# Layer-norm stages of the last phase fused and renumbered, with the direct K-stack stores of the projection phase regrouped

A Trainium2 kernel in raw Bass, reviewed for correctness before it was run.

## The reference

~~~python
import numpy as np
import jax
import jax.numpy as jnp
def _softmax(x, axis=-1):
    return jax.nn.softmax(x, axis=axis)
def _gelu(x):
    return jax.nn.gelu(x, approximate=True)
def _silu(x):
    return jax.nn.silu(x)
def _sigmoid(x):
    return jax.nn.sigmoid(x)
def _layernorm(x, axis=-1, eps=1e-05):
    m = jnp.mean(x, axis=axis, keepdims=True)
    v = jnp.var(x, axis=axis, keepdims=True)
    return (x - m) / jnp.sqrt(v + eps)
def _scatter_add(tgt, idx, src, axis=0):
    return tgt.at[idx].add(src)
def _segment_sum(src, seg, n):
    return jax.ops.segment_sum(src, seg, n)
kernel_name = 'mk_adj_seq_d1_adj_r2_db3cd1'
def setup_inputs(seed: int=0):
    np.random.seed(seed)
    _w = jnp.asarray
    def _rec_inputs():
        import jax
        import jax.numpy as jnp
        _gk = jax.random.key(seed)
        x = -0.0005207 + 1.001 * jax.random.normal(jax.random.fold_in(_gk, 1), (4096, 256), jnp.float32)
        _a = jax.random.bernoulli(jax.random.fold_in(_gk, 2), 0.00195312, (4096, 4096))
        adj = _a.astype(jnp.int32)
        return (x, adj)
    x, adj = _rec_inputs()
    def _L0_gnn_setup():
        import jax, jax.numpy as jnp
        import numpy as np
        D_MODEL = 256
        N_HEADS = 8
        D_K = D_MODEL // N_HEADS
        D_FF = 1024
        N = 2048
        EPS = 1e-05
        def _layer_norm(x, g, b):
            mu = jnp.mean(x, axis=-1, keepdims=True)
            var = jnp.mean(jnp.square(x - mu), axis=-1, keepdims=True)
            return (x - mu) * jax.lax.rsqrt(var + EPS) * g + b
        key = jax.random.key(seed)
        ks = jax.random.split(key, 16)
        s = 1.0 / np.sqrt(D_MODEL)
        sf = 1.0 / np.sqrt(D_FF)
        inp = {'h': jax.random.normal(ks[0], (N, D_MODEL), dtype=jnp.float32), 'adj': jax.random.randint(ks[1], (N, N), 0, 2, dtype=jnp.int32), 'Wq': jax.random.uniform(ks[2], (D_MODEL, D_MODEL), jnp.float32, -s, s), 'bq': jnp.zeros((D_MODEL,), jnp.float32), 'Wk': jax.random.uniform(ks[3], (D_MODEL, D_MODEL), jnp.float32, -s, s), 'bk': jnp.zeros((D_MODEL,), jnp.float32), 'Wv': jax.random.uniform(ks[4], (D_MODEL, D_MODEL), jnp.float32, -s, s), 'bv': jnp.zeros((D_MODEL,), jnp.float32), 'Wo': jax.random.uniform(ks[5], (D_MODEL, D_MODEL), jnp.float32, -s, s), 'bo': jnp.zeros((D_MODEL,), jnp.float32), 'W1': jax.random.uniform(ks[6], (D_FF, D_MODEL), jnp.float32, -s, s), 'b1': jnp.zeros((D_FF,), jnp.float32), 'W2': jax.random.uniform(ks[7], (D_MODEL, D_FF), jnp.float32, -sf, sf), 'b2': jnp.zeros((D_MODEL,), jnp.float32), 'ln1_g': jnp.ones((D_MODEL,), jnp.float32), 'ln1_b': jnp.zeros((D_MODEL,), jnp.float32), 'ln2_g': jnp.ones((D_MODEL,), jnp.float32), 'ln2_b': jnp.zeros((D_MODEL,), jnp.float32)}
        return inp
    _L0_gnn_all = _L0_gnn_setup()
    _L0_gnn_in = {k: v for k, v in _L0_gnn_all.items() if k in ('Wq', 'bq', 'Wk', 'bk', 'Wv', 'bv', 'Wo', 'bo', 'W1', 'b1', 'W2', 'b2', 'ln1_g', 'ln1_b', 'ln2_g', 'ln2_b')}
    del _L0_gnn_all
    return {'x': x, 'adj': adj, 'L0_gnn_Wq': _L0_gnn_in['Wq'], 'L0_gnn_bq': _L0_gnn_in['bq'], 'L0_gnn_Wk': _L0_gnn_in['Wk'], 'L0_gnn_bk': _L0_gnn_in['bk'], 'L0_gnn_Wv': _L0_gnn_in['Wv'], 'L0_gnn_bv': _L0_gnn_in['bv'], 'L0_gnn_Wo': _L0_gnn_in['Wo'], 'L0_gnn_bo': _L0_gnn_in['bo'], 'L0_gnn_W1': _L0_gnn_in['W1'], 'L0_gnn_b1': _L0_gnn_in['b1'], 'L0_gnn_W2': _L0_gnn_in['W2'], 'L0_gnn_b2': _L0_gnn_in['b2'], 'L0_gnn_ln1_g': _L0_gnn_in['ln1_g'], 'L0_gnn_ln1_b': _L0_gnn_in['ln1_b'], 'L0_gnn_ln2_g': _L0_gnn_in['ln2_g'], 'L0_gnn_ln2_b': _L0_gnn_in['ln2_b']}
def reference(x, adj, L0_gnn_Wq, L0_gnn_bq, L0_gnn_Wk, L0_gnn_bk, L0_gnn_Wv, L0_gnn_bv, L0_gnn_Wo, L0_gnn_bo, L0_gnn_W1, L0_gnn_b1, L0_gnn_W2, L0_gnn_b2, L0_gnn_ln1_g, L0_gnn_ln1_b, L0_gnn_ln2_g, L0_gnn_ln2_b):
    import jax
    import jax.numpy as jnp
    def _L0_gnn_ref(h, adj, Wq, bq, Wk, bk, Wv, bv, Wo, bo, W1, b1, W2, b2, ln1_g, ln1_b, ln2_g, ln2_b):
        import jax, jax.numpy as jnp
        import numpy as np
        D_MODEL = 256
        N_HEADS = 8
        D_K = D_MODEL // N_HEADS
        D_FF = 1024
        N = 2048
        EPS = 1e-05
        def _layer_norm(x, g, b):
            mu = jnp.mean(x, axis=-1, keepdims=True)
            var = jnp.mean(jnp.square(x - mu), axis=-1, keepdims=True)
            return (x - mu) * jax.lax.rsqrt(var + EPS) * g + b
        n = h.shape[0]
        mask = adj.astype(jnp.float32) + jnp.eye(n, dtype=jnp.float32)
        q = (h @ Wq.T + bq).reshape(n, N_HEADS, D_K)
        k = (h @ Wk.T + bk).reshape(n, N_HEADS, D_K)
        v = (h @ Wv.T + bv).reshape(n, N_HEADS, D_K)
        scores = jnp.einsum('nhd,mhd->hnm', q, k) / jnp.sqrt(jnp.float32(D_K))
        scores = jnp.where(mask[None, :, :] == 0, jnp.float32(-1000000000.0), scores)
        attn = jax.nn.softmax(scores, axis=-1)
        ctx = jnp.einsum('hnm,mhd->nhd', attn, v).reshape(n, D_MODEL)
        attn_out = ctx @ Wo.T + bo
        h1 = _layer_norm(h + attn_out, ln1_g, ln1_b)
        ff = jax.nn.relu(h1 @ W1.T + b1) @ W2.T + b2
        h2 = _layer_norm(h1 + ff, ln2_g, ln2_b)
        return h2
    x = _L0_gnn_ref(x, adj, L0_gnn_Wq, L0_gnn_bq, L0_gnn_Wk, L0_gnn_bk, L0_gnn_Wv, L0_gnn_bv, L0_gnn_Wo, L0_gnn_bo, L0_gnn_W1, L0_gnn_b1, L0_gnn_W2, L0_gnn_b2, L0_gnn_ln1_g, L0_gnn_ln1_b, L0_gnn_ln2_g, L0_gnn_ln2_b)
    return x
_drawn_inputs = setup_inputs
def setup_inputs(seed=0):
    import zlib
    import numpy as np
    out = dict(_drawn_inputs(seed))
    spreads = {'L0_gnn_bq': (0.0, 0.8),
     'L0_gnn_bk': (0.0, 0.8),
     'L0_gnn_bv': (0.0, 0.1),
     'L0_gnn_bo': (0.0, 0.1),
     'L0_gnn_b1': (0.0, 0.1),
     'L0_gnn_b2': (0.0, 0.1),
     'L0_gnn_ln1_g': (1.0, 0.2),
     'L0_gnn_ln1_b': (0.0, 0.1),
     'L0_gnn_ln2_g': (1.0, 0.2),
     'L0_gnn_ln2_b': (0.0, 0.1)}
    factors = {}
    for name, (base, spread) in spreads.items():
        noise = np.random.default_rng([zlib.crc32(name.encode()), seed]).standard_normal(out[name].shape)
        drawn = base * np.exp(spread * noise) if base else spread * noise
        out[name] = jnp.asarray(drawn.astype(out[name].dtype))
    for name, factor in factors.items():
        out[name] = (out[name] * factor).astype(out[name].dtype)
    return out
~~~

## The kernel before

This version passed the check below.

Parts that the change does not touch are left out, as marked.

~~~python
import concourse.bass as bass
from concourse import mybir
from contextlib import ExitStack
def build_gnn_layer(nc, x, adj, Wq, bq, Wk, bk, Wv, bv, Wo, bo, W1, b1, W2, b2,
                    ln1_g, ln1_b, ln2_g, ln2_b, out):
    fp32, fp32r, bf16, i32 = (mybir.dt.float32, mybir.dt.float32r, mybir.dt.bfloat16, mybir.dt.int32)
    ALU, ACT, AX = mybir.AluOpType, mybir.ActivationFunctionType, mybir.AxisListType
    ds = bass.ds
    N, D = x.shape
    FF = W1.shape[0]
    P = 128
    BANK = 512
    HEADS, DK = 8, 32
    GROUP = P // DK
    GROUPS = HEADS // GROUP
    STACK = 4
    K_HALF = (0, 1, 0, 1)
    Q_HALF = (0, 0, 1, 1)
    KB = D // P
    FB = FF // P
    TILES = N // P
    SUB = BANK // P
    BLOCKS = N // BANK
    SCALE = float(DK) ** -0.5
    MASKED = -1.0e9 / SCALE
    LOWEST = -3.0e38
    CHUNKS = N // BANK
    CONV = BANK
    CONVS = N // CONV
    PAIRED = 2
    EARLY = 2 * PAIRED
    STEP_CHUNKS = PAIRED * CHUNKS
    EPS = 1e-5
    k_halves = nc.dram_tensor("k_halves", (2, D, N), fp32, kind="Internal").ap()
    q_halves = nc.dram_tensor("q_halves", (2, D, N), fp32, kind="Internal").ap()
    v_late = nc.dram_tensor("v_late", (N, P), fp32, kind="Internal").ap()
    ctx_dram = nc.dram_tensor("ctx_rows", (N, D), fp32, kind="Internal").ap()
# ... lines 38 to 44 left out
    def allocators(stack):
        def sb(name, shape, dt=fp32):
            return stack.enter_context(nc.sbuf_tensor(name, shape, dt))
        def bank(name):
            return stack.enter_context(nc.psum_tensor(name, [P, BANK], fp32))
        def sem(name):
            return stack.enter_context(nc.semaphore(name))
# ... lines 52 to 55 left out
    with whole:
# ... lines 57 to 102 left out
        def convert_tile(pool, counts, g, tg, buf, after_part=None):
# ... lines 104 to 113 left out
            nc.gpsimd.tensor_scalar(mask_diag[:, :], adj_diag[:, :], 0.0, MASKED, ALU.is_equal,
                                    ALU.mult).then_inc(diag_step, 1)
            if looped:
                wait_then_add(pool, diag_step, step_next, 3)
# ... lines 118 to 122 left out
            for c in range(CONVS):
# ... lines 124 to 131 left out
                nc.gpsimd.tensor_scalar(mask[buf][:, c * CONV:(c + 1) * CONV], adj_part[c % 2][:, :],
                                        0.0, MASKED, ALU.is_equal, ALU.mult).then_inc(adj_used, 1)
                if after_part:
                    after_part(c)
# ... lines 136 to 142 left out
        with ExitStack() as stage:
# ... lines 144 to 176 left out
            PAIRS = BLOCKS // 2
            STORES = 3
            DIRECT = STACK * GROUP
            ORDER = ((1, 2, 3, 0), (0, 1, 2, 3))
            def half(par, o, which):
                if o == 0:
                    return direct[:, which, par * BANK:(par + 1) * BANK]
                return halves[par][o - 1][:, which, :]
            def pairwise(eng, pair):
                pair(0)
# ... lines 187 to 229 left out
            def _(sp):
                def load_x(b, par):
                    sp.dma_start(x_rows[par][:, :, :], token_block(x, b)).then_inc(x_in[par], 16)
                for rows, w in zip(w_rows, (Wk, Wq, Wv)):
                    sp.dma_start(rows[:, :, :], w.rearrange("(f p) d -> p f d", p=P)).then_inc(w_in, 16)
                load_x(0, 0)
                with nc.allow_non_contiguous_dma(reason="two columns of biases"):
                    sp.dma_start(bias_k[:, :], bk.rearrange("(f p) -> p f", p=P)).then_inc(bias_in, 16)
                    sp.dma_start(bias_q[:, :], bq.rearrange("(f p) -> p f", p=P)).then_inc(bias_in, 16)
                for s in range(2):
                    sp.dma_start(bias_v[:, s, :], bv.partition_broadcast(P)).then_inc(bias_in, 16)
                load_x(1, 1)
                low_next = expected(sp)
                def pair(i, last):
                    plain = isinstance(i, int)
                    for par in range(2):
                        if not last:
                            sp.wait_ge(x_turned, 4 * i + 2 * par + 2)
                            load_x(2 * i + 2 + par, par)
                        for nth, o in enumerate(ORDER[par]):
                            if par == 0 and o == 0:
                                continue
                            step = 2 if par == 0 and nth == 2 else 1
                            if plain:
                                sp.wait_ge(low_ready, 8 * i + 4 * par + nth + 1)
                            elif o <= 2:
                                wait_then_add(sp, low_ready, low_next, step)
                            else:
                                sp.wait_ge(low_ready, low_next)
                            if o > 0:
                                dst, g = (k_halves, q_halves)[o // KB], o % KB
                                sp.dma_start(
                                    dst[:, g * P:(g + 1) * P, ds((2 * i + par) * BANK, BANK)].rearrange("r p n -> p r n"),
                                    halves[par][o - 1][:, :, :].bitcast(fp32)).then_inc(halves_stored[par], 16)
                            if not plain and o > 2:
                                sp.reg_alu(low_next, low_next, step, ALU.add)
                            if par == 1:
                                r = nth
                                for h in range(GROUP):
                                    sp.dma_start(
                                        k_stack[h][r * DK:(r + 1) * DK, ds(2 * i * BANK, 2 * BANK)].bitcast(fp32),
                                        direct[h * DK:(h + 1) * DK, K_HALF[r], :].bitcast(fp32)
                                    ).then_inc(direct_stored, 16)
                pair(0, False)
                sp.wait_ge(halves_stored[0], 16 * STORES)
                for tile in range(EARLY):
                    load_q(sp, 0, tile, tile)
                sp.reg_mov(low_next, 8 + 1)
                with sp.Fori(1, PAIRS - 1) as i:
                    pair(i, False)
                pair(PAIRS - 1, True)
                sp.wait_ge(v_ready, 2 * BLOCKS)
                store_v(sp, BLOCKS - 1).then_inc(last_v_stored, 16)
                sp.wait_ge(last_v_stored, 16)
                sp.wait_ge(direct_stored, 16 * DIRECT * PAIRS)
                for par in range(2):
                    sp.wait_ge(halves_stored[par], PAIRS * STORES * 16)
            @block.tensor
            def _(pe):
                pe.wait_ge(ident_ready, 1)
                pe.wait_ge(w_in, 48)
                for w in range(3):
                    if w == 2:
                        pe.wait_ge(w_copied, 1)
                    for c in range(KB):
                        for f in range(KB):
                            last = nc.tensor.transpose(w_ps[w % 2][:, c * D + f * P:c * D + (f + 1) * P],
                                                       w_rows[w][:, f, c * P:(c + 1) * P], ident[:, :])
# ... lines 298 to 307 left out
                def pair(i):
                    for par in range(2):
                        pe.wait_ge(x_copied, 4 * i + 2 * par + 2)
                        for nth, o in enumerate(ORDER[par]):
                            w, f = o // KB, o % KB
                            n = 8 * i + 4 * par + nth
                            wait_reused(pe, low_ready, n - 1)
                            for c in range(KB):
                                last = nc.tensor.matmul(qk_ps[nth % 2][:, :], w_cols[w][:, c, f * P:(f + 1) * P],
                                                        x_cols[par][:, c, :], start=(c == 0), stop=(c == KB - 1))
                            last.then_inc(qk_done, 1)
# ... lines 319 to 337 left out
            def _(act):
# ... lines 339 to 343 left out
                def pair(i):
                    for par in range(2):
                        wait_reused(act, v_done, 4 * i + 2 * par - 2)
                        for c in range(KB):
                            act.wait_ge(x_turned, 4 * i + 2 * par + c + 1)
                            nc.scalar.activation(x_cols[par][:, c, :], x_ps[c][:, :], ACT.Copy).then_inc(x_copied, 1)
                        for nth, o in enumerate(ORDER[par]):
                            wait_stored(act, i, par, o)
                            bias = (bias_k, bias_q)[o // KB]
                            act.wait_ge(qk_done, 8 * i + 4 * par + nth + 1)
                            nc.scalar.activation(half(par, o, 0), qk_ps[nth % 2][:, :], ACT.Identity,
                                                 bias=bias[:, o % KB:o % KB + 1]).then_inc(high_ready, 1)
                pairwise(act, pair)
            @block.vector
            def _(dve):
                dve.wait_ge(bias_in, 64)
                def pair(i):
                    for par in range(2):
                        for nth, o in enumerate(ORDER[par]):
                            wait_stored(dve, i, par, o)
                            bias = (bias_k, bias_q)[o // KB]
                            dve.wait_ge(high_ready, 8 * i + 4 * par + nth + 1)
                            nc.vector.scalar_tensor_tensor(
                                out=half(par, o, 1), in0=qk_ps[nth % 2][:, :], scalar=bias[:, o % KB:o % KB + 1],
                                in1=half(par, o, 0).bitcast(fp32), op0=ALU.add,
                                op1=ALU.subtract).then_inc(low_ready, 1)
                        for k in range(2):
                            dve.wait_ge(v_done, 4 * i + 2 * par + k + 1)
# ... lines 372 to 378 left out
        with ExitStack() as stage:
            sb, bank, sem = allocators(stage)
            TURNS = 4
            UNITS = TILES * HEADS // PAIRED
            HALF_UNITS = UNITS // GROUPS
            STEPS = 2 * GROUP
            FILL = 2
            BEHIND = 2
# ... lines 387 to 442 left out
            def _(sp):
                def load_k(g, h):
                    sp.wait_ge(scored, STEP_CHUNKS * (g * HALF_UNITS - GROUP + h + 1))
                    rows = ds((g * GROUP + h) * DK, DK)
                    for r in range(STACK):
                        sp.dma_start(k_stack[h][r * DK:(r + 1) * DK, :].bitcast(fp32),
                                     k_halves[K_HALF[r], rows, :]).then_inc(k_in[h], 16)
                def load_v(g, c):
                    sp.wait_ge(weighed, CHUNKS * (g * HALF_UNITS - 1) + c + 1)
# ... lines 452 to 499 left out
                for k, a in row_names.items():
                    sp.dma_start(rows_of[k][:, :], a.partition_broadcast(P)).then_inc(rows_in, 16)
                sp.wait_ge(scored, STEP_CHUNKS * (UNITS - GROUP + 3))
                for par in range(2):
                    sp.dma_start(x_in_sb[par][:, :, :], token_block(x, par)).then_inc(xr_in[par], 16)
                with nc.allow_non_contiguous_dma(reason="eight columns of biases"):
                    sp.dma_start(b1_cols[:, :], b1.rearrange("(f p) -> p f", p=P)).then_inc(rows_in, 16)
# ... lines 507 to 517 left out
            def _(pe):
                def step(u, m, n):
                    h, pair_buf = m % GROUP, m // GROUP * PAIRED
                    for c in range(CHUNKS):
# ... lines 522 to 524 left out
                        if has(u, 0):
                            if c == 0 and n is not None and HALF_UNITS <= n < HALF_UNITS + GROUP:
                                pe.wait_ge(k_in[h], 16 * STACK)
                            for s in range(PAIRED):
                                if c == 0 and h == 0:
                                    pe.wait_ge(q_in[pair_buf + s], 8 * (u - m) + 16 * STACK)
                                if n is None or n >= FILL:
                                    pe.wait_ge(masked, STEP_CHUNKS * u + PAIRED * c + s - 1)
# ... lines 533 to 626 left out
            def _(dve):
# ... lines 628 to 631 left out
                def step(u, m, n):
                    h, pair_buf = m % GROUP, m // GROUP * PAIRED
                    for c in range(CHUNKS):
                        if has(u, 0):
                            if c == 0 and h == 0:
                                dve.wait_ge(mask_ready, pair_count(u - m, m // GROUP) * PAIRED)
                            for s in range(PAIRED):
# ... lines 639 to 643 left out
                                nc.vector.tensor_tensor_reduce(
                                    out=exps[m % 2][s][:, cols], in0=score_bank(n, c, s)[:, :],
                                    in1=mask[pair_buf + s][:, cols],
                                    scale=1.0, scalar=LOWEST, op0=ALU.add, op1=ALU.max,
                                    accum_out=part_max[:, m % 2, s, c:c + 1]).then_inc(masked, 1)
                        if c % 2 == 0 and has(u, 2):
                            copy_group(dve, nc.vector.tensor_copy, u - 2, n, c, 1).then_inc(dve_copied, 1)
                        if c == 0 and has(u, 2):
                            v, b = u - 2, m % 2
                            dve.wait_ge(exped, 4 * v + 4)
                            nc.vector.tensor_tensor(row_sum[:, b, :], half_sums[:, b, 0, :],
                                                    half_sums[:, b, 1, :], ALU.add).then_inc(sum_found, 1)
                        if c == 4 and has(u, 2):
                            v, b = u - 2, m % 2
                            dve.wait_ge(sum_found, v + 1)
                            nc.vector.reciprocal(inv_sum[:, b, :], row_sum[:, b, :]).then_inc(inv_ready, 1)
                        if c == BEHIND + 1 and has(u, 3):
                            v = u - 3
                            dve.wait_ge(weighed, CHUNKS * (v + 1))
                            if n is None or n > 3:
                                dve.wait_ge(folded, v)
                            nc.vector.tensor_copy(ctx_cols[:, :],
                                                  ctx_ps[(m - 3) % 2][:, 0:PAIRED * P]).then_inc(ctx_copied, 1)
                        if c == BEHIND + 3 and has(u, 3):
# ... lines 668 to 672 left out
                            for s in range(PAIRED):
                                last = nc.vector.tensor_scalar(
                                    ctx_rows[s][:, head * DK:(head + 1) * DK],
                                    ctx_ps[b][:, PAIRED * P + s * DK:PAIRED * P + (s + 1) * DK],
                                    inv_sum[:, b, s:s + 1], None, ALU.mult)
                            last.then_inc(normed, 1)
                    if has(u, 0):
                        b = m % 2
                        dve.wait_ge(masked, STEP_CHUNKS * u + STEP_CHUNKS)
                        nc.vector.reduce_max(row_max[:, b, :], part_max[:, b, :, :],
                                             AX.X).then_inc(max_found, 1)
                        dve.wait_ge(max_found, u + 1)
                        nc.vector.tensor_scalar(neg_max[:, b, :], row_max[:, b, :], -SCALE,
                                                None, ALU.mult).then_inc(max_ready, 1)
                def pair_count(first, second):
                    return first // GROUP + second + 1
                every_step(dve, step, lambda start: dve.reg_mov(scored_next, STEP_CHUNKS * start + 1))
        with ExitStack() as stage:
            sb, bank, sem = allocators(stage)
            wo_cols = sb("wo_cols", [P, KB, D])
            w1_cols = sb("w1_cols", [P, KB, FF])
            w2_cols = sb("w2_cols", [P, FB, D])
            ctx_t = sb("ctx_t", [P, KB, BANK])
            h1 = [sb(f"h1_{i}", [P, SUB, D]) for i in range(2)]
            h1_t = [sb(f"h1_t{i}", [P, KB, BANK]) for i in range(2)]
            hidden = sb("hidden", [P, FB, BANK])
            pre = [sb(f"pre{i}", [P, SUB, D]) for i in range(2)]
            stats = [sb(f"stats{i}", [P, SUB, 6]) for i in range(2)]
            mean_var = [sb(f"mean_var{i}", [P, SUB, 2]) for i in range(2)]
            var_eps = [sb(f"var_eps{i}", [P, SUB]) for i in range(2)]
            idle = sb("idle", [P, 1])
            std = [sb(f"std{i}", [P, SUB]) for i in range(2)]
            std_inv = [sb(f"std_inv{i}", [P, SUB]) for i in range(2)]
            newton = [sb(f"newton{i}", [P, SUB]) for i in range(2)]
            final = [sb(f"final{i}", [P, SUB, D]) for i in range(2)]
            turn_ps = [bank(f"c_turn_ps{i}") for i in range(2)]
            wo_ps = [bank(f"wo_ps{i}") for i in range(2)]
            up_ps = [bank(f"up_ps{i}") for i in range(2)]
            down_ps = [bank(f"down_ps{i}") for i in range(2)]
            wt_turned = sem("wt_turned")
            wt_copied = sem("wt_copied")
# ... lines 714 to 716 left out
            h1_copied = sem("h1_copied")
            wo_done = sem("wo_done")
            wo_read = sem("wo_read")
            h1_ready = sem("h1_ready")
            up_done = sem("up_done")
            up_read = sem("up_read")
            down_done = sem("down_done")
            down_read = sem("down_read")
            ln_step = sem("ln_step")
            std_ready = sem("std_ready")
            final_ready = sem("final_ready")
            out_stored = [sem(f"out_stored{i}") for i in range(2)]
            PAIRS = BLOCKS // 2
            other_banks = up_ps + down_ps
            block = stage.enter_context(nc.Block())
            @block.sync
            def _(sp):
                def load(b, par):
                    sp.wait_ge(wo_read, 2 * b - 2)
                    sp.dma_start(ctx_in_sb[par][:, :, :], token_block(ctx_dram, b)).then_inc(ctx_in[par], 16)
                    sp.dma_start(x_in_sb[par][:, :, :], token_block(x, b)).then_inc(xr_in[par], 16)
                def store(b, par):
                    sp.wait_ge(final_ready, b + 1)
                    sp.dma_start(token_block(out, b), final[par][:, :, :]).then_inc(out_stored[par], 16)
                with sp.Fori(0, PAIRS - 1) as i:
                    for par in range(2):
                        load(2 * i + 2 + par, par)
                        store(2 * i + par, par)
                for par in range(2):
                    store(BLOCKS - 2 + par, par)
                for par in range(2):
                    sp.wait_ge(out_stored[par], 16 * PAIRS)
            NORM = 2 + 16
            def ln1_before(b):
                return NORM * (2 * b - 1)
            def ln2_before(b, last_block):
                return NORM * (2 * b + (1 if last_block else 2))
            def blockwise(eng, step):
                for b in range(3):
                    step(b, b % 2, b == 0, False)
                with eng.Fori(0, (BLOCKS - 4) // 2) as i:
                    for j in range(2):
                        step(2 * i + 3 + j, (3 + j) % 2, False, False)
                step(BLOCKS - 1, 1, False, True)
            @block.tensor
            def _(pe):
                pe.wait_ge(wts_in, 48)
                def turn_pair(rows, f0, bank):
                    for c in range(KB):
                        for f in range(2):
                            last = nc.tensor.transpose(bank[:, (2 * c + f) * P:(2 * c + f + 1) * P],
                                                       rows[:, f0 + f, c * P:(c + 1) * P], ident[:, :])
                    last.then_inc(wt_turned, 1)
                def turn_ctx(b, par, first):
                    pe.wait_ge(ctx_in[par], 8 * (b - par) + 16)
                    for c in range(KB):
                        if not first:
                            pe.wait_ge(wo_read, 2 * b)
                        for s in range(SUB):
                            last = nc.tensor.transpose(wo_ps[c][:, s * P:(s + 1) * P],
                                                       ctx_in_sb[par][:, s, c * P:(c + 1) * P], ident[:, :])
                        last.then_inc(ctx_turned, 1)
                def project(b):
                    pe.wait_ge(ctx_copied, 2 * b + 2)
                    for k in range(2):
                        for s in range(2):
                            for c in range(KB):
                                last = nc.tensor.matmul(wo_ps[k][:, s * D:(s + 1) * D],
                                                        ctx_t[:, c, (2 * k + s) * P:(2 * k + s + 1) * P],
                                                        wo_cols[:, c, :], start=(c == 0), stop=(c == KB - 1))
                        last.then_inc(wo_done, 1)
                def turn_h1(b, par):
                    pe.wait_ge(h1_ready, b + 1)
                    for c in range(KB):
                        for s in range(SUB):
                            last = nc.tensor.transpose(turn_ps[c][:, s * P:(s + 1) * P],
                                                       h1[par][:, s, c * P:(c + 1) * P], ident[:, :])
                        last.then_inc(h1_turned, 1)
                def up(b, par, first):
# ... lines 796 to 803 left out
                def down(b, first):
                    pe.wait_ge(up_read, FB * b + FB)
                    for k in range(2):
                        if not first:
                            pe.wait_ge(down_read, 2 * b)
                        for s in range(2):
                            for m in range(FB):
                                last = nc.tensor.matmul(down_ps[k][:, s * D:(s + 1) * D],
                                                        hidden[:, m, (2 * k + s) * P:(2 * k + s + 1) * P],
                                                        w2_cols[:, m, :], start=(m == 0), stop=(m == FB - 1))
                        last.then_inc(down_done, 1)
                turn_pair(wo_rows, 0, turn_ps[0])
                turn_ctx(0, 0, True)
                pe.wait_ge(wt_copied, 1)
                project(0)
                for n, (f0, bank) in enumerate(zip(range(0, FB, 2), other_banks)):
                    turn_pair(w1_rows, f0, bank)
                for n, (m0, bank) in enumerate(zip(range(0, FB, 2), other_banks)):
                    pe.wait_ge(wt_copied, 1 + n + 1)
                    for m in range(2):
                        for f in range(KB):
                            last = nc.tensor.transpose(bank[:, (2 * m + f) * P:(2 * m + f + 1) * P],
                                                       w2_rows[:, f, (m0 + m) * P:(m0 + m + 1) * P], ident[:, :])
                    last.then_inc(wt_turned, 1)
# ... lines 828 to 842 left out
            def _(act):
                def copy_pair(n, cols, f0, bank):
                    act.wait_ge(wt_turned, n)
                    nc.scalar.activation(cols[:, :, f0 * P:(f0 + 2) * P],
                                         bank[:, :].rearrange("p (c n) -> p c n", c=KB),
                                         ACT.Copy).then_inc(wt_copied, 1)
                def ctx_copy(b, first):
                    for c in range(KB):
                        act.wait_ge(ctx_turned, 2 * b + c + 1)
                        if not first:
                            act.wait_ge(wo_done, 2 * b)
                        nc.scalar.activation(ctx_t[:, c, :], wo_ps[c][:, :], ACT.Copy).then_inc(ctx_copied, 1)
                def h1_copy(b, par, early):
                    for c in range(KB):
                        act.wait_ge(h1_turned, 2 * b + c + 1)
                        if not early:
                            act.wait_ge(up_done, FB * (b - 1))
                        nc.scalar.activation(h1_t[par][:, c, :], turn_ps[c][:, :], ACT.Copy).then_inc(h1_copied, 1)
                def root(w, before):
                    act.wait_ge(ln_step, before + 11)
                    nc.scalar.activation(std[w][:, :], var_eps[w][:, :], ACT.Sqrt).then_inc(std_ready, 1)
                copy_pair(1, wo_cols, 0, turn_ps[0])
                ctx_copy(0, True)
                act.wait_ge(rows_in, 16 * (len(row_names) + 1))
                for n, bank in enumerate(other_banks):
                    copy_pair(2 + n, w1_cols, 2 * n, bank)
                for n, bank in enumerate(other_banks):
                    act.wait_ge(wt_turned, 2 + len(other_banks) + n)
                    nc.scalar.activation(w2_cols[:, 2 * n:2 * n + 2, :],
                                         bank[:, :].rearrange("p (m n) -> p m n", m=2),
                                         ACT.Copy).then_inc(wt_copied, 1)
                ctx_copy(1, False)
                root(0, 0)
                h1_copy(0, 0, True)
                def step(b, par, first, last):
                    if not (first or last):
                        ctx_copy(b + 1, False)
                    for m in range(FB):
                        if m == 2 and not first:
                            root(1, ln2_before(b - 1, False))
                        act.wait_ge(up_done, FB * b + m + 1)
                        if not first:
                            act.wait_ge(down_done, 2 * b)
                        nc.scalar.activation(hidden[:, m, :], up_ps[m % 2][:, :], ACT.Relu,
                                             bias=b1_cols[:, m:m + 1]).then_inc(up_read, 1)
                    if not last:
                        root(0, ln1_before(b + 1))
                        h1_copy(b + 1, 1 - par, first)
                blockwise(act, step)
                root(1, ln2_before(BLOCKS - 1, True))
            @block.vector
            def _(dve):
                def norm(w, done, which, gain, shift, to, end):
                    for s in range(SUB):
                        nc.vector.bn_stats(stats[w][:, s, :], pre[w][:, s, :]).then_inc(ln_step, 1)
                    dve.wait_ge(ln_step, done + 4)
                    nc.vector.memset(idle[:, :], 0.0)
                    for s in range(SUB):
                        nc.vector.bn_aggr(mean_var[w][:, s, :], stats[w][:, s, :]).then_inc(ln_step, 1)
                    dve.wait_ge(ln_step, done + 8)
                    nc.vector.tensor_scalar(var_eps[w][:, :], mean_var[w][:, :, 1], EPS, None,
                                            ALU.add).then_inc(ln_step, 1)
                    dve.wait_ge(std_ready, which + 1)
                    nc.vector.reciprocal(std_inv[w][:, :], std[w][:, :]).then_inc(ln_step, 1)
                    dve.wait_ge(ln_step, done + 10)
                    nc.vector.tensor_tensor(newton[w][:, :], std_inv[w][:, :], std_inv[w][:, :],
                                            ALU.mult).then_inc(ln_step, 1)
                    dve.wait_ge(ln_step, done + 11)
                    nc.vector.tensor_tensor(newton[w][:, :], newton[w][:, :], var_eps[w][:, :],
                                            ALU.mult).then_inc(ln_step, 1)
                    dve.wait_ge(ln_step, done + 12)
                    nc.vector.tensor_scalar(newton[w][:, :], newton[w][:, :], -0.5, 1.5, ALU.mult,
                                            ALU.add).then_inc(ln_step, 1)
                    dve.wait_ge(ln_step, done + 13)
                    nc.vector.tensor_tensor(std_inv[w][:, :], std_inv[w][:, :], newton[w][:, :],
                                            ALU.mult).then_inc(ln_step, 1)
                    dve.wait_ge(ln_step, done + 14)
                    for s in range(SUB):
                        last = nc.vector.tensor_scalar(to[:, s, :], pre[w][:, s, :], mean_var[w][:, s, 0:1],
                                                       std_inv[w][:, s:s + 1], ALU.subtract, ALU.mult)
                    last.then_inc(ln_step, 1)
                    dve.wait_ge(ln_step, done + 15)
                    for s in range(SUB):
                        last = nc.vector.tensor_tensor(to[:, s, :], to[:, s, :], rows_of[gain][:, :], ALU.mult)
                    last.then_inc(ln_step, 1)
                    dve.wait_ge(ln_step, done + 16)
                    for s in range(SUB):
                        last = nc.vector.tensor_tensor(to[:, s, :], to[:, s, :], rows_of[shift][:, :], ALU.add)
                    last.then_inc(end, 1)
                def ln1(b, par, early):
                    done = 0 if early else ln1_before(b)
                    dve.wait_ge(xr_in[par], 8 * (b - par) + 16)
                    for k in range(2):
                        dve.wait_ge(wo_done, 2 * b + k + 1)
                        for s in range(2):
                            last = nc.vector.tensor_tensor(pre[0][:, 2 * k + s, :], wo_ps[k][:, s * D:(s + 1) * D],
                                                           rows_of["bo"][:, :], ALU.add)
                        last.then_inc(ln_step, 1)
                    dve.wait_ge(ln_step, done + 2)
                    for k in range(2):
                        last = nc.vector.tensor_tensor(pre[0][:, 2 * k:2 * k + 2, :], pre[0][:, 2 * k:2 * k + 2, :],
                                                       x_in_sb[par][:, 2 * k:2 * k + 2, :], ALU.add)
                        last.then_inc(wo_read, 1)
                    dve.wait_ge(wo_read, 2 * b + 2)
                    norm(0, done + 2, 0 if early else 2 * b - 1, "g1", "s1", h1[par], h1_ready)
                def ln2(b, par, early, last_block):
                    done = ln2_before(b, last_block)
                    dve.wait_ge(h1_ready, b + 1)
                    for k in range(2):
                        dve.wait_ge(down_done, 2 * b + k + 1)
                        for s in range(2):
                            last = nc.vector.tensor_tensor(pre[1][:, 2 * k + s, :], down_ps[k][:, s * D:(s + 1) * D],
                                                           rows_of["b2"][:, :], ALU.add)
                        last.then_inc(ln_step, 1)
                    dve.wait_ge(ln_step, done + 2)
                    for k in range(2):
                        last = nc.vector.tensor_tensor(pre[1][:, 2 * k:2 * k + 2, :], pre[1][:, 2 * k:2 * k + 2, :],
                                                       h1[par][:, 2 * k:2 * k + 2, :], ALU.add)
                        last.then_inc(down_read, 1)
                    dve.wait_ge(down_read, 2 * b + 2)
                    if not early:
                        dve.wait_ge(out_stored[par], 8 * (b - par))
                    norm(1, done + 2, 2 * b + (1 if last_block else 2), "g2", "s2", final[par], final_ready)
                dve.wait_ge(rows_in, 16 * (len(row_names) + 1))
                ln1(0, 0, True)
                def step(b, par, first, last):
                    if not first:
                        ln2(b - 1, 1 - par, isinstance(b, int) and b < 3, False)
                    if not last:
                        ln1(b + 1, 1 - par, False)
                blockwise(dve, step)
                ln2(BLOCKS - 1, 1, False, True)
_INS = ["x", "adj", "L0_gnn_Wq", "L0_gnn_bq", "L0_gnn_Wk", "L0_gnn_bk", "L0_gnn_Wv", "L0_gnn_bv", "L0_gnn_Wo",
        "L0_gnn_bo", "L0_gnn_W1", "L0_gnn_b1", "L0_gnn_W2", "L0_gnn_b2", "L0_gnn_ln1_g", "L0_gnn_ln1_b",
        "L0_gnn_ln2_g", "L0_gnn_ln2_b"]
def kernel(**inputs):
    import numpy as _np
    import concourse.bacc as _bacc
    from concourse import mybir as _mybir
    from concourse.bass_utils import run_bass_kernel_spmd as _run
    nc = _bacc.Bacc("TRN2", target_bir_lowering=False, num_devices=1)
    arrays, args = {}, []
    for name in _INS:
        a = _np.ascontiguousarray(inputs[name])
        arrays[f"in_{name}"] = a
        args.append(nc.dram_tensor(f"in_{name}", a.shape, _mybir.dt.from_np(a.dtype), kind="ExternalInput").ap())
    out = nc.dram_tensor("out_h2", inputs["x"].shape, _mybir.dt.float32, kind="ExternalOutput").ap()
    build_gnn_layer(nc, *args, out)
    r = _run(nc, [arrays], core_ids=[0])
    return r.results[0]["out_h2"]
~~~

## The change

In the last phase, both residual-and-layer-norm sequences move into one shared `norm` routine. It works in halves, so the bias add, residual add and `bn_stats` of one half follow each other without waiting for the second matmul bank. Mean subtraction and gain become one `scalar_tensor_tensor` that runs while ScalarE takes the square root. The scale by the inverse deviation and the shift become a second one, so each norm needs fewer VectorE passes and `NORM` becomes 17. In the projection phase, the sixteen `k_stack` copies of a pair are issued together as soon as `direct` is complete, and stay spread out only in the last pair.

~~~diff
--- before.py
+++ after.py
@@ -262,10 +262,10 @@
                                     dst[:, g * P:(g + 1) * P, ds((2 * i + par) * BANK, BANK)].rearrange("r p n -> p r n"),
                                     halves[par][o - 1][:, :, :].bitcast(fp32)).then_inc(halves_stored[par], 16)
                             if not plain and o > 2:
                                 sp.reg_alu(low_next, low_next, step, ALU.add)
-                            if par == 1:
-                                r = nth
+                            rows = (nth,) if last else range(STACK) if nth == 0 else ()
+                            for r in rows if par == 1 else ():
                                 for h in range(GROUP):
                                     sp.dma_start(
                                         k_stack[h][r * DK:(r + 1) * DK, ds(2 * i * BANK, 2 * BANK)].bitcast(fp32),
                                         direct[h * DK:(h + 1) * DK, K_HALF[r], :].bitcast(fp32)
@@ -745,9 +745,9 @@
                 for par in range(2):
                     store(BLOCKS - 2 + par, par)
                 for par in range(2):
                     sp.wait_ge(out_stored[par], 16 * PAIRS)
-            NORM = 2 + 16
+            NORM = 17
             def ln1_before(b):
                 return NORM * (2 * b - 1)
             def ln2_before(b, last_block):
                 return NORM * (2 * b + (1 if last_block else 2))
@@ -891,79 +891,63 @@
                 blockwise(act, step)
                 root(1, ln2_before(BLOCKS - 1, True))
             @block.vector
             def _(dve):
-                def norm(w, done, which, gain, shift, to, end):
-                    for s in range(SUB):
-                        nc.vector.bn_stats(stats[w][:, s, :], pre[w][:, s, :]).then_inc(ln_step, 1)
-                    dve.wait_ge(ln_step, done + 4)
+                def norm(w, b, done, which, matmuls, bias, bank, read, residual, gain, shift, to, end):
+                    for k in range(2):
+                        dve.wait_ge(matmuls, 2 * b + k + 1)
+                        for s in range(2):
+                            last = nc.vector.tensor_tensor(pre[w][:, 2 * k + s, :], bank[k][:, s * D:(s + 1) * D],
+                                                           rows_of[bias][:, :], ALU.add)
+                        last.then_inc(ln_step, 1)
+                        dve.wait_ge(ln_step, done + 3 * k + 1)
+                        nc.vector.tensor_tensor(pre[w][:, 2 * k:2 * k + 2, :], pre[w][:, 2 * k:2 * k + 2, :],
+                                                residual[:, 2 * k:2 * k + 2, :], ALU.add).then_inc(read, 1)
+                        dve.wait_ge(read, 2 * b + k + 1)
+                        for s in range(2 * k, 2 * k + 2):
+                            nc.vector.bn_stats(stats[w][:, s, :], pre[w][:, s, :]).then_inc(ln_step, 1)
+                    dve.wait_ge(ln_step, done + 6)
                     nc.vector.memset(idle[:, :], 0.0)
                     for s in range(SUB):
                         nc.vector.bn_aggr(mean_var[w][:, s, :], stats[w][:, s, :]).then_inc(ln_step, 1)
-                    dve.wait_ge(ln_step, done + 8)
+                    dve.wait_ge(ln_step, done + 10)
                     nc.vector.tensor_scalar(var_eps[w][:, :], mean_var[w][:, :, 1], EPS, None,
                                             ALU.add).then_inc(ln_step, 1)
+                    for s in range(SUB):
+                        last = nc.vector.scalar_tensor_tensor(
+                            out=pre[w][:, s, :], in0=pre[w][:, s, :], scalar=mean_var[w][:, s, 0:1],
+                            in1=rows_of[gain][:, :], op0=ALU.subtract, op1=ALU.mult)
+                    last.then_inc(ln_step, 1)
                     dve.wait_ge(std_ready, which + 1)
                     nc.vector.reciprocal(std_inv[w][:, :], std[w][:, :]).then_inc(ln_step, 1)
-                    dve.wait_ge(ln_step, done + 10)
+                    dve.wait_ge(ln_step, done + 13)
                     nc.vector.tensor_tensor(newton[w][:, :], std_inv[w][:, :], std_inv[w][:, :],
                                             ALU.mult).then_inc(ln_step, 1)
-                    dve.wait_ge(ln_step, done + 11)
+                    dve.wait_ge(ln_step, done + 14)
                     nc.vector.tensor_tensor(newton[w][:, :], newton[w][:, :], var_eps[w][:, :],
                                             ALU.mult).then_inc(ln_step, 1)
-                    dve.wait_ge(ln_step, done + 12)
+                    dve.wait_ge(ln_step, done + 15)
                     nc.vector.tensor_scalar(newton[w][:, :], newton[w][:, :], -0.5, 1.5, ALU.mult,
                                             ALU.add).then_inc(ln_step, 1)
-                    dve.wait_ge(ln_step, done + 13)
+                    dve.wait_ge(ln_step, done + 16)
                     nc.vector.tensor_tensor(std_inv[w][:, :], std_inv[w][:, :], newton[w][:, :],
                                             ALU.mult).then_inc(ln_step, 1)
-                    dve.wait_ge(ln_step, done + 14)
+                    dve.wait_ge(ln_step, done + 17)
                     for s in range(SUB):
-                        last = nc.vector.tensor_scalar(to[:, s, :], pre[w][:, s, :], mean_var[w][:, s, 0:1],
-                                                       std_inv[w][:, s:s + 1], ALU.subtract, ALU.mult)
-                    last.then_inc(ln_step, 1)
-                    dve.wait_ge(ln_step, done + 15)
-                    for s in range(SUB):
-                        last = nc.vector.tensor_tensor(to[:, s, :], to[:, s, :], rows_of[gain][:, :], ALU.mult)
-                    last.then_inc(ln_step, 1)
-                    dve.wait_ge(ln_step, done + 16)
-                    for s in range(SUB):
-                        last = nc.vector.tensor_tensor(to[:, s, :], to[:, s, :], rows_of[shift][:, :], ALU.add)
+                        last = nc.vector.scalar_tensor_tensor(
+                            out=to[:, s, :], in0=pre[w][:, s, :], scalar=std_inv[w][:, s:s + 1],
+                            in1=rows_of[shift][:, :], op0=ALU.mult, op1=ALU.add)
                     last.then_inc(end, 1)
                 def ln1(b, par, early):
-                    done = 0 if early else ln1_before(b)
                     dve.wait_ge(xr_in[par], 8 * (b - par) + 16)
-                    for k in range(2):
-                        dve.wait_ge(wo_done, 2 * b + k + 1)
-                        for s in range(2):
-                            last = nc.vector.tensor_tensor(pre[0][:, 2 * k + s, :], wo_ps[k][:, s * D:(s + 1) * D],
-                                                           rows_of["bo"][:, :], ALU.add)
-                        last.then_inc(ln_step, 1)
-                    dve.wait_ge(ln_step, done + 2)
-                    for k in range(2):
-                        last = nc.vector.tensor_tensor(pre[0][:, 2 * k:2 * k + 2, :], pre[0][:, 2 * k:2 * k + 2, :],
-                                                       x_in_sb[par][:, 2 * k:2 * k + 2, :], ALU.add)
-                        last.then_inc(wo_read, 1)
-                    dve.wait_ge(wo_read, 2 * b + 2)
-                    norm(0, done + 2, 0 if early else 2 * b - 1, "g1", "s1", h1[par], h1_ready)
+                    norm(0, b, 0 if early else ln1_before(b), 0 if early else 2 * b - 1, wo_done, "bo", wo_ps,
+                         wo_read, x_in_sb[par], "g1", "s1", h1[par], h1_ready)
                 def ln2(b, par, early, last_block):
-                    done = ln2_before(b, last_block)
                     dve.wait_ge(h1_ready, b + 1)
-                    for k in range(2):
-                        dve.wait_ge(down_done, 2 * b + k + 1)
-                        for s in range(2):
-                            last = nc.vector.tensor_tensor(pre[1][:, 2 * k + s, :], down_ps[k][:, s * D:(s + 1) * D],
-                                                           rows_of["b2"][:, :], ALU.add)
-                        last.then_inc(ln_step, 1)
-                    dve.wait_ge(ln_step, done + 2)
-                    for k in range(2):
-                        last = nc.vector.tensor_tensor(pre[1][:, 2 * k:2 * k + 2, :], pre[1][:, 2 * k:2 * k + 2, :],
-                                                       h1[par][:, 2 * k:2 * k + 2, :], ALU.add)
-                        last.then_inc(down_read, 1)
-                    dve.wait_ge(down_read, 2 * b + 2)
                     if not early:
                         dve.wait_ge(out_stored[par], 8 * (b - par))
-                    norm(1, done + 2, 2 * b + (1 if last_block else 2), "g2", "s2", final[par], final_ready)
+                    norm(1, b, ln2_before(b, last_block), 2 * b + (1 if last_block else 2), down_done, "b2",
+                         down_ps, down_read, h1[par], "g2", "s2", final[par], final_ready)
                 dve.wait_ge(rows_in, 16 * (len(row_names) + 1))
                 ln1(0, 0, True)
                 def step(b, par, first, last):
                     if not first:
~~~

## The check

The check is the build for the chip, then a run in the instruction-level simulator with its race detector on. The run must end, and the outputs must be finite and agree with the reference within bounds. The ways it can end:

A. it passes
B. a data race: two accesses to the same memory (SBUF, PSUM or DRAM) that nothing orders, a PSUM bank conflict among them
C. a semaphore race: a wait that different increments can meet, or an increment or clear that is not ordered with a wait and can change what the wait sees
D. deadlock or hang: instructions wait on each other for ever, whether the build finds the cycle, the simulator stops, or the run times out
E. NaN or inf turns up in an output or on the way
F. wrong values: finite, but they differ from the reference by more than the check allows
G. a read of memory that was never written or still holds another tile's data, or an access out of bounds
H. the build refuses the kernel: no space, an operand or instruction that the hardware rules do not allow, or a check of the builder such as low-precision accumulation
I. the chip stops the program with an error

## The review, before the run

**`ln_step` counts.** From `done`, half 0 adds 1 for the bias and 2 for `bn_stats`, giving 3. Half 1 brings it to 4 and then 6.
- The wait `done + 3 * k + 1` asks for 1 and then 4, which matches. `done + 6` covers all four `bn_stats`.
- Four `bn_aggr` make 10, `var_eps` 11, the last centred product 12 and the reciprocal 13. The Newton steps make 14, 15 and 16, and the `std_inv` product 17.
- Every wait (10, 13, 14, 15, 16, 17) names the increment it needs, and the total of 17 equals `NORM = 17`.
- The sequence is ln1(0), ln1(1), ln2(0), ln1(2), and so on. ln1(b) is norm number 2b−1, ln2(b) is 2b+2, and the last ln2 is 2·7+1 = 15. The two `_before` functions agree.

**ScalarE `root`.** It waits for `before + 11`, which is still `var_eps`. Increment 12 may now arrive before ScalarE looks. It comes later from the same in-order engine, so 11 still implies `var_eps`. `var_eps` and `std` are reused only after `std_ready` and the reciprocal.

**Read after write on VectorE.**
- The residual add waits for the bias add through `ln_step`. `bn_stats` waits through `read, 2 * b + k + 1`.
- The centred product reads `mean_var` after `done + 10`, and overwrites `pre` after `done + 6` has covered `bn_stats`.
- The final op reads `pre` and `std_inv` after `done + 17`, which lies past increment 12.
- Only the last of four operations increments; the old version relied on the same pattern.

**PSUM and input reuse.** `read` is raised by the residual add, which has already waited for that half's bias add. `wo_read` or `down_read` at 2b therefore still means both banks were drained. `turn_ctx`, `down` and `load` keep their meaning. VectorE on bank 0 while PE fills bank 1 is unchanged.

**Moved `out_stored` wait.** ln2(b) now waits for store(b−2) before its adds. SyncE reaches that store after load(b), which needs `wo_read` ≥ 2b−2, that is ln1(b−2). VectorE has passed ln1(b−1) and ln2(b−2) by then, so there is no cycle.

**Least trusted place: reuse of `pre`.** The final op now reads `pre[w]`, and norm(w) runs twice in a row at ln1(0)→ln1(1) and at ln2(6)→ln2(7). The next bias add writes `pre[w][:, 0, :]` with no semaphore covering those final reads. This is write after read on one engine. VectorE is strict FIFO (the Trainium skill, "TensorE: Matmul & The Clock Gate"), and three other operations separate the read of row 0 from its overwrite. The hazard that needs a semaphore is a read of a fresh write, and none is left bare. A detector that also wants a semaphore for same-engine write after read would report it here.

**`k_stack` stores.** `ORDER[1]` puts o = 0 first and `ORDER[0]` puts it last. At par 1, nth 0 the wait is 8i+5, so both column halves of `direct`, high and low, are complete.
- In the loop, `low_next` runs 9, 10, 11, 13, which agrees.
- Each pair still issues 4·4 = 16 copies, all at nth 0 or four per nth in the last pair. `direct_stored` totals are unchanged.
- The order of `halves_stored` increments is unchanged. `rows` is local to `pair`.

**Operands and numerics.** The result is ((x−mean)·gain)·inv+shift in fp32, the same formula reordered. `scalar_tensor_tensor` with a [P, 1] scalar was already in use, and its SBUF operands all start at partition 0. In-place use of `pre` already existed in the residual add. No buffer was added, and every element is written before it is read.

A 78%, B 10%, C 3%, D 3%, E 1%, F 2%, G 1%, H 2%, I 0%

Forecast: A

## The result

The version failed with a data race.

~~~text
RaceCondition: Single-core race (core 0)
WRITE(pre0) without proper synchronization with prior op READ(pre0) which is DVE instruction #5598, but this WRITE is only synchronized with DVE instructions through #5597.
Prior Instruction I-15071 : DVE TensorScalarPtr wait:S[ln_step]>=17 out=[dt.float32@h1_0_set:[[1024, 128], [1, 256]]] in=[dt.float32@pre0_set:[[1024, 128], [1, 256]], dt.float32@std_inv0_set:[[4, 128], [1, 1]], dt.float32@row_s1_set:[[256, 128], [1, 256]]] op0=AluOpType.mult reverse0=False op1=AluOpType.add reverse1=False apply_transpose=False is_tensor_scalar_addr=False is_scalar_tensor_tensor=True is_tensor_tensor_scan=False negate_second_output=False 
Current Instruction I-15077 : DVE TensorTensor wait:S[wo_done]>=3 out=[dt.float32@pre0_set:[[1024, 128], [1, 256]]] in=[dt.float32@wo_ps0_set:[[512, 128], [1, 256]], dt.float32@row_bo_set:[[256, 128], [1, 256]]] op=AluOpType.add 
~~~

## The repair

A later version passed the same check. Against the failing version:

~~~diff
--- before.py
+++ after.py
@@ -933,22 +933,26 @@
                                             ALU.mult).then_inc(ln_step, 1)
                     dve.wait_ge(ln_step, done + 17)
                     for s in range(SUB):
                         last = nc.vector.scalar_tensor_tensor(
                             out=to[:, s, :], in0=pre[w][:, s, :], scalar=std_inv[w][:, s:s + 1],
                             in1=rows_of[shift][:, :], op0=ALU.mult, op1=ALU.add)
                     last.then_inc(end, 1)
                 def ln1(b, par, early):
                     dve.wait_ge(xr_in[par], 8 * (b - par) + 16)
+                    if not early:
+                        dve.wait_ge(h1_ready, b)
                     norm(0, b, 0 if early else ln1_before(b), 0 if early else 2 * b - 1, wo_done, "bo", wo_ps,
                          wo_read, x_in_sb[par], "g1", "s1", h1[par], h1_ready)
                 def ln2(b, par, early, last_block):
                     dve.wait_ge(h1_ready, b + 1)
+                    if not isinstance(b, int) or b > 0:
+                        dve.wait_ge(final_ready, b)
                     if not early:
                         dve.wait_ge(out_stored[par], 8 * (b - par))
                     norm(1, b, ln2_before(b, last_block), 2 * b + (1 if last_block else 2), down_done, "b2",
                          down_ps, down_read, h1[par], "g2", "s2", final[par], final_ready)
                 dve.wait_ge(rows_in, 16 * (len(row_names) + 1))
                 ln1(0, 0, True)
                 def step(b, par, first, last):
                     if not first:
                         ln2(b - 1, 1 - par, isinstance(b, int) and b < 3, False)
~~~

## Which parts matter

Each of these was run through the same check:

- only the part of the repair at lines 942 to 942 (from `norm(0, b, 0 if early else ln1_before(b), 0 if early else 2 * b - 1, w`) of the failing version: failed with a data race, as before
- only the part of the repair at lines 946 to 946 (from `if not early:`) of the failing version: failed with a data race, as before

## Why

The fault is a write after read on `pre0`, inside VectorE's own stream, with no semaphore wait that orders the two.

The change moved the last read of `pre[w]` to the end of `norm`. The final four operations are now `out=to[:, s, :], in0=pre[w][:, s, :], scalar=std_inv[w][:, s:s + 1]`, and only the fourth increments, with `last.then_inc(end, 1)`. For w = 0, `end` is `h1_ready`. The next norm with the same `w` begins by writing `pre[w][:, 2 * k + s, :]` in the bias add.

The message can be placed by its waits. The prior operation waits for `S[ln_step]>=17`, which is `done + 17` with done = 0, so it belongs to `ln1(0, 0, True)`. The current one waits for `S[wo_done]>=3`, which is `2 * b + k + 1` with b = 1 and k = 0, so it is the first bias add of ln1(1). In `blockwise`, step 0 skips ln2 and calls ln1(1) at once, so the two norms are adjacent.

Between them VectorE waits only for `xr_in[par]` and `wo_done`. The first comes from a DMA. In the lines shown, the second reaches back to VectorE's work in this phase only through `turn_ctx`, whose `pe.wait_ge(wo_read, 2 * b)` names a residual add early in ln1(0). The strongest order is therefore VectorE's own wait for 17, raised by the `std_inv` product directly before the four final operations. That fits "only synchronized with DVE instructions through #5597", with #5598 the first of the four.

The kernel before was ordered here. Its last reader of `pre` was the `tensor_scalar` into `to`, followed by `dve.wait_ge(ln_step, done + 15)` and then two more passes over `to`. The fusion removed those passes and their waits with them.

The same adjacency occurs once more. With BLOCKS = 8, step(7) runs ln2(6) and no ln1, and then `ln2(BLOCKS - 1, 1, False, True)` writes `pre1`. Its `h1_ready` wait concerns ln1(7). Its `out_stored[par]` wait is for 48, three stores of odd blocks, none of which is block 6. Elsewhere the two norms alternate, and the `ln_step` waits of the one between name later VectorE increments, which cover the earlier reads.

The repair adds two waits. `dve.wait_ge(h1_ready, b)` in ln1 puts the write behind the fourth final operation of ln1(b−1). `dve.wait_ge(final_ready, b)` in ln2 does the same for ln2(b−1). Each part alone still fails with a data race, so both are needed. With the first alone, the count above leaves ln2(6)→ln2(7). With the second alone, ln1(0)→ln1(1) is untouched. The messages of those two runs are not printed, so this matching is by reading.

The waits create a real order; they do not merely hide the accesses from the detector. They name increments from earlier in the same stream, so they add no cycle. By the count, only ln1(1) and ln2(7) need them; a repair limited to those two calls is not run.

The `k_stack` regrouping, `NORM = 17` and the `ln_step` numbering stand unchanged in the version that passed, so they are not part of the fault.

## On a chip

Harm on a chip is doubtful and not settled by anything shown: the Trainium skill, "VectorE: DVE Perf Modes", measures stale data for a same-engine read after write without a semaphore, but gives no such measurement for a write after read. By the code, at least three other VectorE operations lie between the read of a row and its overwrite in an in-order queue, so the checker may be the only one to object.

## The review in hindsight

The review found the exact place. It named `pre` as least trusted and gave both adjacent pairs, ln1(0)→ln1(1) and ln2(6)→ln2(7). It then forecast A, with B at 10%.

The step that went wrong is "The hazard that needs a semaphore is a read of a fresh write, and none is left bare." That judged the chip's likely behaviour from strict FIFO order, while the check includes a race detector that reports accesses nothing orders. The review even wrote that "A detector that also wants a semaphore for same-engine write after read would report it here", yet gave a data race only 10%.

The diff offered evidence. The kernel before had `dve.wait_ge(ln_step, done + 15)` after its last read of `pre`, so its pass showed nothing about a bare same-engine write after read on `pre`. Asking what ordered this reuse in the passing version would have pointed to the deleted waits.

The count of `ln_step` and the PSUM reasoning held up.

## What to carry to other kernels

When passes are fused, find the new last reader of each scratch buffer and the first writer of its next use, and name a semaphore wait between them that cannot be met until that reader has finished, even when both are on one engine; here the `xr_in` and `wo_done` waits lay between and did not order them. This check's detector reported a same-engine write after read that program order alone separated. Look especially at the first and last trips of a pipelined loop, where a stage that normally lies between two uses is skipped. If the pattern occurs in two symmetric stages, repair both: here either half alone still failed.
